# A change to a kernel

A Trainium2 kernel in raw Bass for eight cores. Each change is traced through the code before it is run; then its result is given, and at the end why.

## The inputs

The reference program's inputs, by name, type and shape, before any split over the cores:

~~~text
x: float32 [2, 512, 128]
cond_1024: float32 [2, 128]
L0_cond_w_q: float32 [128, 128]
L0_cond_b_q: float32 [128]
L0_cond_w_k: float32 [128, 128]
L0_cond_b_k: float32 [128]
L0_cond_w_v: float32 [128, 128]
L0_cond_b_v: float32 [128]
L0_cond_w_o: float32 [128, 128]
L0_cond_b_o: float32 [128]
L0_cond_w_f1: float32 [128, 512]
L0_cond_b_f1: float32 [512]
L0_cond_w_f2: float32 [512, 128]
L0_cond_b_f2: float32 [128]
L0_cond_w_ada: float32 [128, 768]
L0_cond_b_ada: float32 [768]
L0_ffn_wqkv: float32 [2, 128, 1536]
L0_ffn_q_scale: float32 [2, 64]
L0_ffn_k_scale: float32 [2, 64]
L0_ffn_wo: float32 [2, 512, 128]
L0_ffn_ln_g: float32 [2, 128]
L0_ffn_ln_b: float32 [2, 128]
L0_ffn_w1: float32 [2, 128, 682]
L0_ffn_b1: float32 [2, 682]
L0_ffn_w2: float32 [2, 341, 128]
L0_ffn_b2: float32 [2, 128]
~~~

## The kernel

This version passes the check below. Parts that the changes do not touch are left out, as marked.

~~~python
import math
from contextlib import ExitStack
import concourse.bass as bass
from concourse import mybir
F32 = mybir.dt.float32
F16 = mybir.dt.float16
BF16 = mybir.dt.bfloat16
I32 = mybir.dt.int32
ALU = mybir.AluOpType
ACT = mybir.ActivationFunctionType
AXX = mybir.AxisListType.X
P = 128
CORES_PER_BATCH = 4
WARM = 14
WIN = 64
QK_SCALE = 8.0
HALO = 2 * (WIN + 2)
EPS = 1e-7
MAX_TANH = 0.99998998641967773438
MAX_ARTANH = 0.5 * math.log((1 + MAX_TANH) / (1 - MAX_TANH))
EXP_SCALE_BITS = 12
RSQRT_MAGIC = 0x5F1A3FF9
RSQRT_A1, RSQRT_B1 = -3.1810379028320312, 2.9611756801605225
RSQRT_A2, RSQRT_B2 = -0.677375078201294, 0.9602981805801392
SMALL_NORM = 1 / 32
SMALL_RATIO = math.atanh(SMALL_NORM) / SMALL_NORM
HEADS, LOCAL_DIM, LOCAL_HEADS, DIM, FF, DEPTH = 16, 64, 8, 128, 512, 2
INNER = LOCAL_DIM * LOCAL_HEADS
HID = int(DIM * 4 * 2 / 3)
HID_CHUNKS = [(c, min(P, HID - c)) for c in range(0, HID, P)]
NH = len(HID_CHUNKS)
GROUPS = HEADS // 4
FF_CHUNKS = FF // P
LOCAL_TILES = 2
WINDOWS = LOCAL_TILES * 2 - 1
QUERIES = WINDOWS * WIN
PACKS = {
# ... lines 38 to 45 left out
def adaln_ffn_kernel(nc, x, ada_pack, eye_pack, pre_pack, post_pack, local_pack, layer_pack, out):
    S, D = x.shape
    T = S // P
    TQ = LOCAL_TILES
    SQ = TQ * P
    H, HD, G = HEADS, D // HEADS, GROUPS
    FC = FF_CHUNKS
    LD, LH = LOCAL_DIM, LOCAL_HEADS
    PAIRS = LH // 2
    HC = HID_CHUNKS
    NW = WINDOWS
    QN = QUERIES
    beta = lambda a, b: math.exp(math.lgamma(a) + math.lgamma(b) - math.lgamma(a + b))
    RATIO = beta(HD / 2, 0.5) / beta(D / 2, 0.5)
    UNITS = [(g, 0, SQ) for g in range(G - 1)] + [(G - 1, t * P, P) for t in range(TQ)]
    NU = len(UNITS)
    NS = NU * T
    with ExitStack() as ctx:
        def sb(name, shape, dt=F32):
            return ctx.enter_context(nc.sbuf_tensor(name, shape, dt))
        bank = ctx.enter_context(nc.psum_tensor("bank", [P, 8, 512], F32))
        def bk(i, n=512, at=0):
            return bank[:, i, at:at + n]
        parts = {}
        def pack(name, key=None):
            fields = PACKS[name]
            room = sb(f"pack_{key or name}", [P, sum(n for _, n in fields)])
            at = 0
            for field, n in fields:
                parts[field if key is None else (field, key)] = room[:, at:at + n]
                at += n
            return room
        ada_room, eye_room, pre_room, post_room, local_room = (pack(n) for n in ("ada", "eye", "pre", "post", "local"))
        layer_room = [pack("layer", l) for l in range(DEPTH)]
        eye_f = parts["eye"]
        w_kvq, b_kvq = parts["w_kvq"], parts["b_kvq"]
        w_ada = parts["w_ada"]
        w_o, b_o = parts["w_o"], parts["b_o"]
        w_f1, b_f1, b_f2 = parts["w_f1"], parts["b_f1"], parts["b_f2"]
        w_f2 = parts["w_f2"].rearrange("p (c n) -> p c n", c=FC)
        rope = [parts[n].rearrange("p (k t) -> p k t", k=2) for n in ("rope_q", "rope_k")]
        scales = parts["scales"].rearrange("p (l k) -> p l k", l=DEPTH)
        gather = parts["gather"].rearrange("p (r m) -> p r m", r=PAIRS)
        spread = parts["spread"].rearrange("p (r m) -> p r m", r=PAIRS)
        pick = parts["pick"].rearrange("p (a n) -> p a n", a=2)
        masks = parts["masks"]
        shift = parts["shift"].rearrange("p (k m) -> p k m", k=3)
        wqkv = [parts["wqkv", l] for l in range(DEPTH)]
        wqk_half = [parts["wqk_half", l] for l in range(DEPTH)]
        wo = [parts["wo", l].rearrange("p (c n) -> p c n", n=D) for l in range(DEPTH)]
        w1 = [parts["w1", l] for l in range(DEPTH)]
        w2 = [parts["w2", l].rearrange("p (c n) -> p c n", n=D) for l in range(DEPTH)]
        b1 = [parts["b1", l].rearrange("p (k c) -> p k c", k=2) for l in range(DEPTH)]
        ln = [parts["ln", l] for l in range(DEPTH)]
        b2 = [parts["b2", l] for l in range(DEPTH)]
        eye_h = sb("eye_h", [P, P], F16)
        eye_b = sb("eye_b", [P, P], BF16)
        mask_b = sb("mask_b", [P, NW, P], BF16)
        ones_col = sb("ones_col", [P, 1])
        warm = sb("warm", [P, P], F16)
        room = sb("room", [P, 9 * 1024])
        def carve(at, pattern, dt=F32, **sizes):
            n = math.prod(sizes.values()) // (4 // mybir.dt.size(dt))
            a = room[:, at[0]:at[0] + n]
            at[0] += n
            return (a if dt == F32 else a.bitcast(dt)).rearrange(f"p ({pattern}) -> p {pattern}", **sizes)
        in_attention, in_layers = [0], [0]
        x_in = sb("x_in", [P, T, D])
        cond_rep = sb("cond_rep", [P, P])
        ada_col = sb("ada_col", [P, 2])
        ada_row = sb("ada_row", [P, 4, D])
        bn6 = sb("bn6", [P, T, 12])
        mean_var = sb("mean_var", [P, T, 2])
        sml = sb("sml", [P, 32, T])
        n_heads = (2 * T + TQ) * H
        n_all = 2 * T + TQ
        root = sb("root", [P, 3, n_heads + n_all])
        xn = sb("xn", [P, T, D])
        hT = sb("hT", [P, S])
        hT_sq = sb("hT_sq", [P, S])
        u_kv = carve(in_attention, "t i h d", t=T, i=2, h=H, d=HD)
        u_q = carve(in_attention, "t h d", t=TQ, h=H, d=HD)
        u_sq = carve(in_attention, "t n", t=T, n=3 * D)
        norm2 = sb("norm2", [P, n_heads + n_all])
        factor = sb("factor", [P, n_heads + n_all])
        k_f = carve(in_attention, "t h d", t=T, h=H, d=HD)
        q_f = carve(in_attention, "t h d", t=TQ, h=H, d=HD)
        k_split = carve(in_attention, "t h i d", F16, t=T, h=H, i=4, d=HD)
        q_split = carve(in_attention, "t h i d", F16, t=TQ, h=H, i=4, d=HD)
        v_aug = sb("v_aug", [P, T, H, 32])
        k_T = sb("k_T", [P, G, S], F16)
        q_pad = sb("q_pad", [P, G, 4, SQ], F16)
        probs = carve(in_attention, "r i n", r=3, i=2, n=512)
        o_raw = sb("o_raw", [P, 2, SQ])
        den_r = sb("den_r", [P, TQ, 4])
        o_tok = sb("o_tok", [P, TQ, H, HD])
        o_T = sb("o_T", [P, SQ])
        a_sb = sb("a_sb", [P, TQ, D])
        w_sb = sb("w_sb", [P, TQ, D])
        junk = sb("junk", [P, 8, D], BF16)
        junk_act = sb("junk_act", [P, 4, D], BF16)
        x_mid = sb("x_mid", [P, TQ, D])
        z_T = sb("z_T", [P, FC, SQ])
        z_sq = sb("z_sq", [P, FC, SQ])
        x_layer = sb("x_layer", [P, DEPTH + 1, TQ, D])
        x_between = sb("x_between", [P, DEPTH, TQ, D])
        hs_T = sb("hs_T", [P, SQ])
        rope_l = [[sb(f"rope_{n}{l}", [P, 2, m]) for n, m in (("q", QN), ("k", SQ))] for l in range(DEPTH)]
        q_terms = carve(in_layers, "r i t", r=PAIRS, i=2, t=QN)
        k_terms = carve(in_layers, "r i t", r=PAIRS, i=2, t=SQ)
        q_sq = carve(in_layers, "r t", r=PAIRS, t=QN)
        k_sq = carve(in_layers, "r t", r=PAIRS, t=SQ)
        k_rot = carve(in_layers, "r t", r=PAIRS, t=SQ)
        qk_norm = sb("qk_norm", [P, 2 * WIN])
        qk_inv = sb("qk_inv", [P, 2 * WIN])
        q_inv = sb("q_inv", [P, NW * PAIRS])
        v_loc = sb("v_loc", [P, NW, LH, LD + 1])
        q_loc = sb("q_loc", [P, PAIRS, QN])
        k_loc = sb("k_loc", [P, PAIRS, SQ])
        less_max = sb("less_max", [P, NW, PAIRS])
        less_logit = sb("less_logit", [P, NW, PAIRS])
        p_loc = sb("p_loc", [P, NW, PAIRS, P])
        pT_loc = sb("pT_loc", [P, NW, PAIRS, P])
        o_den = sb("o_den", [P, NW, PAIRS])
        o_loc = sb("o_loc", [P, NW, PAIRS, LD])
        oT_loc = sb("oT_loc", [P, TQ, 2, 2, P])
        gate_T = sb("gate_T", [P, NH, SQ])
        names = """warm_s x_in_s ada_in eye_in pre_in post_in local_in layer_in_0 layer_in_1 out_s eyes zero_s
        cond_rep_s ada_mm ada_s dve_step ln_num ln_den xn_s xT_mm hT_s hsq_s hn_mm cut_s ucut_s u_pool qkv_mm u_s usq_s head_s v_s kq_f_s high_s split_s late_split_s
        qT_mm kT_mm qT_act qT_dve kT_act kT_dve scores_mm probs_s pv_mm oraw_s oturn_mm otok_s oT_mm oT_s wo_mm asq_s gated_s tanh_in tanh_s a_s
        h2_s h2T_mm h2T_s z_mm z_s zsq_s zn_mm z2_mm x_s rope_s
        lT_mm lT_act lT_dve lk_mm lq_mm lv_mm lksq_s lqsq_s lkterms_s lqterms_s lkrot_s lqrot_s lkn_mm lqn_mm lqkinv_s lkb_mm lkeys_s lpick_mm lqinv_s lv_s lvmid_s
        ls_mm lmax_s lp_s lpT_mm lpT_act lpT_dve lpv_mm lo_s loT_mm loT_s lwo_mm lx1_s lsh_mm lhn_s lhT_mm lhT_act lhT_dve lg_mm la_mm lgate_s lff_s lf2_mm""".split()
        q = {n: ctx.enter_context(nc.semaphore(n)) for n in names}
        ADA, ROW, XT, NORMS = 7, 0, (6, 1), 7
        QKV = (2, 3, 4, 5)
        IDLE = 5
        KT, QT = (0, 2, 4, 5), (6, 7)
        TURN, HEADS_T = 6, 5
        WO, H2T, Z, ZN, Z2 = 7, 4, (0, 1, 2, 3), (6, 7), (4, 5)
        of_tile = [range(4 * t, 4 * t + 4) for t in range(TQ)]
        each = lambda i: [of_tile[t][i] for t in range(TQ)]
        L_HS = (7, 5)
        L_K, L_Q = (0, 1, 2, 3), (4, 6, 5, 7)
        L_KN, L_V, L_KB, L_QI = 0, (1, 2), (4, 5, 6, 7), 3
        W_S, W_PT, W_PV, W_OT = (0, 1, 2), (4, 5, 6), (0, 1, 2), (4, 5, 6)
        W_WO = (W_OT[0], W_OT[2])
        F_GATE, F_HID, F_UP, F_OUT, F_HT = each(0), each(1), each(2), each(2), each(3)
        Q_ACT = ((0, 3), (1, 3), (0, 2))
        def turned_f16(b):
            return bk(b, G * P // 2).bitcast(F16).rearrange("p (g t) -> p g t", g=G)
        def twice(a):
            return a.rearrange("p t h d -> p (t h) d").unsqueeze(2).to_broadcast([P, a.shape[1] * H, 2, HD])
        def four(a):
            return a.rearrange("p t h i d -> p (t h) i d")
        block = ctx.enter_context(nc.Block())
        @block.sync
        def _(sp):
            sp.dma_start(x_in[:, :, :], x.rearrange("(t p) d -> p t d", p=P)).then_inc(q["x_in_s"], 16)
            sp.dma_start(ada_room[:, :], ada_pack).then_inc(q["ada_in"], 16)
            sp.dma_start(eye_room[:, :], eye_pack).then_inc(q["eye_in"], 16)
            sp.dma_start(pre_room[:, :], pre_pack).then_inc(q["pre_in"], 16)
            sp.dma_start(post_room[:, :], post_pack).then_inc(q["post_in"], 16)
            sp.dma_start(local_room[:, :], local_pack).then_inc(q["local_in"], 16)
            for l in range(DEPTH):
                sp.dma_start(layer_room[l][:, :], layer_pack[l]).then_inc(q[f"layer_in_{l}"], 16)
            for t in range(TQ):
                sp.wait_ge(q["x_s"], DEPTH * TQ + t + 1)
                sp.dma_start(out[t * P:(t + 1) * P, :], x_layer[:, DEPTH, t, :]).then_inc(q["out_s"], 16)
            sp.wait_ge(q["out_s"], 16 * TQ)
        @block.gpsimd
        def _(pool):
            pool_v = nc.gpsimd
            pool_v.memset(q_pad[:, :, :, :].rearrange("p g j t -> p (g j t)").bitcast(I32), 0).then_inc(q["zero_s"], 1)
            pool_v.memset(v_aug[:, :, :, :], 0.0).then_inc(q["zero_s"], 1)
            pool.wait_ge(q["zero_s"], 2)
            pool_v.memset(v_aug[:, :, :, HD:HD + 1], RATIO).then_inc(q["zero_s"], 1)
            pool_v.memset(oT_loc[:, 0, :, :, :], 0.0).then_inc(q["zero_s"], 1)
            pool_v.memset(v_loc[:, :, :, LD:LD + 1], 1.0).then_inc(q["zero_s"], 1)
            pool.wait_ge(q["ada_in"], 16)
            pool_v.tensor_copy(cond_rep[:, :], parts["cond"].to_broadcast([P, P])).then_inc(q["cond_rep_s"], 1)
            pool.wait_ge(q["eye_in"], 16)
            pool_v.tensor_copy(eye_h[:, :], eye_f).then_inc(q["eyes"], 1)
            pool_v.tensor_copy(eye_b[:, :], eye_f).then_inc(q["eyes"], 1)
            pool.wait_ge(q["pre_in"], 16)
            for t in range(TQ, T):
                pool.wait_ge(q["ucut_s"], t - TQ + 1)
                to = u_kv[:, t, :, :, :].rearrange("p i h d -> p (i h d)")
                pool_v.tensor_tensor(to, to, b_kvq[:, 0:2 * D], ALU.add).then_inc(q["u_pool"], 1)
            pool.wait_ge(q["zero_s"], 3)
            pool.wait_ge(q["head_s"], 1)
            kv_f = factor[:, 0:2 * T * H].rearrange("p (t i h) -> p t i h", t=T, i=2)
            for t in range(T):
                pool_v.tensor_tensor(v_aug[:, t, :, 0:HD], u_kv[:, t, 1, :, :],
                                     kv_f[:, t, 1, :].unsqueeze(2).to_broadcast([P, H, HD]), ALU.mult).then_inc(q["v_s"], 1)
            pool.wait_ge(q["high_s"], 3)
            ks = four(k_split[:, T // 2:])
            pool_v.tensor_tensor(ks[:, :, 1:4:2, :], twice(k_f[:, T // 2:]), ks[:, :, 0:3:2, :], ALU.subtract).then_inc(q["late_split_s"], 1)
            pool.wait_ge(q["local_in"], 16)
            for l in range(DEPTH):
                for x in range(2):
                    for k in range(2):
                        pool_v.tensor_scalar(rope_l[l][x][:, k, :], rope[x][:, k, :], scales[:, l, 2 * x + k:2 * x + k + 1], None,
                                             ALU.mult).then_inc(q["rope_s"], 1)
            for l in range(DEPTH):
                for r in range(PAIRS):
                    pool.wait_ge(q["lkterms_s"], l * PAIRS + r + 1)
                    pool_v.tensor_tensor(k_rot[:, r, :], k_terms[:, r, 0, :], k_terms[:, r, 1, :], ALU.add).then_inc(q["lkrot_s"], 1)
                for r in range(PAIRS):
                    pool.wait_ge(q["lqterms_s"], l * PAIRS + r + 1)
                    pool_v.tensor_tensor(q_loc[:, r, :], q_terms[:, r, 0, :], q_terms[:, r, 1, :], ALU.add).then_inc(q["lqrot_s"], 1)
                for t in range(TQ):
                    half = slice(WIN, P) if t == 0 else slice(0, WIN)
                    pool.wait_ge(q["lqrot_s"], (l + 1) * PAIRS)
                    pool.wait_ge(q["lv_s"], l * TQ + t + 1)
                    pool_v.tensor_copy(v_loc[half, 1, :, 0:LD], v_loc[half, 2 * t, :, 0:LD]).then_inc(q["lvmid_s"], 1)
        @block.tensor
        def _(pe):
            mm, tr = nc.tensor.matmul, nc.tensor.transpose
            def stay_awake(spare, n):
                for _ in range(n):
                    mm(bk(spare), warm[:, :], warm[:, :].unsqueeze(1).to_broadcast([P, 4, P]), start=True, stop=True)
            pe.wait_ge(q["warm_s"], 1)
            stay_awake(QKV[0], WARM)
            pe.wait_ge(q["ada_in"], 16)
            for k in range(2):
                last = mm(bank[:, ADA, k:k + 1], w_ada[:, k * D:(k + 1) * D], parts["cond"], start=True, stop=True)
            last.then_inc(q["ada_mm"], 1)
            pe.wait_ge(q["cond_rep_s"], 1)
            mm(bk(ROW), cond_rep[:, :], w_ada[:, 2 * D:6 * D], start=True, stop=True).then_inc(q["ada_mm"], 1)
            stay_awake(QKV[0], 6)
            pe.wait_ge(q["eye_in"], 16)
            for t in range(T):
                pe.wait_ge(q["xn_s"], t + 1)
                tr(bank[:, XT[t // 2], t % 2 * P:(t % 2 + 1) * P], xn[:, t, :], eye_f).then_inc(q["xT_mm"], 1)
            pe.wait_ge(q["pre_in"], 16)
            def project_in(t):
                pe.wait_ge(q["hT_s"], t // 2 + 1)
                n = 3 * D if t < TQ else 2 * D
                mm(bk(QKV[t], n), hT[:, t * P:(t + 1) * P], w_kvq[:, 0:n], start=True, stop=True).then_inc(q["qkv_mm"], 1)
            project_in(0)
            for i, half in enumerate((1, 0)):
                pe.wait_ge(q["hsq_s"], i + 1)
                for t in range(half * T // 2, (half + 1) * T // 2):
                    last = mm(bank[:, NORMS, 16 + t:17 + t], hT_sq[:, t * P:(t + 1) * P], ones_col[:, :], start=True, stop=True)
            last.then_inc(q["hn_mm"], 1)
            for t in range(1, T):
                project_in(t)
            for step, n in ((1, 6), (TQ, 21)):
                pe.wait_ge(q["u_s"], step)
                stay_awake(XT[0], n)
            pe.wait_ge(q["head_s"], 1)
            stay_awake(XT[0], 10)
            pe.wait_ge(q["eyes"], 1)
            for split, to, n, done in ((q_split, QT, TQ, "qT_mm"), (k_split, KT, T, "kT_mm")):
                for t in range(n):
                    if t < T // 2:
                        pe.wait_ge(q["split_s"], 1 if split is q_split else 2)
                    else:
                        pe.wait_ge(q["late_split_s"], 1)
                    for g in range(G):
                        last = tr(bank[:, to[t], :].bitcast(F16)[:, g * P:(g + 1) * P],
                                  split[:, t, 4 * g:4 * g + 4, :, :].rearrange("p a b c -> p (a b c)"), eye_h[:, :])
                    last.then_inc(q[done], 1)
                stay_awake(XT[1], 2 if split is q_split else 4)
            def scores(n):
                u, kt = divmod(n, T)
                g, first, width = UNITS[u]
                if n == 0:
# ... lines 315 to 339 left out
            def turn(u):
                pe.wait_ge(q["oraw_s"], u + 1)
                for at in range(0, UNITS[u][2], P):
                    last = tr(bk(TURN, P, at), o_raw[:, u % 2, at:at + P], eye_f)
                last.then_inc(q["oturn_mm"], 1)
            def heads_T(t):
                pe.wait_ge(q["otok_s"], NU - TQ + t + 1)
                tr(bk(HEADS_T, P, t * P), o_tok[:, t, :, :].rearrange("p h d -> p (h d)"), eye_f).then_inc(q["oT_mm"], 1)
            def project(t):
                pe.wait_ge(q["oT_s"], t + 1)
                mm(bk(WO, P, t * P), o_T[:, t * P:(t + 1) * P], w_o, start=False, stop=True, skip_group_check=True).then_inc(q["wo_mm"], 1)
            for n in range(NS + 4):
                if n < NS:
                    scores(n)
                if n == 1:
                    pe.wait_ge(q["post_in"], 16)
                    for t in range(TQ):
                        mm(bk(WO, P, t * P), eye_f, b_o, start=(t == 0), stop=False, skip_group_check=True)
# ... lines 358 to 379 left out
            def z_out(c):
                pe.wait_ge(q["z_s"], c + 1)
                for t in range(TQ):
                    last = mm(bk(Z2[t], D), z_T[:, c, t * P:(t + 1) * P], w_f2[:, c, :], start=(c == 0), stop=(c == FC - 1))
                return last
            def z_norm(c):
                pe.wait_ge(q["zsq_s"], c + 1)
                for t in range(TQ):
                    last = mm(bk(ZN[t], 1), z_sq[:, c, t * P:(t + 1) * P], ones_col[:, :], start=(c == 0), stop=(c == FC - 1))
                return last
# ... lines 390 to 400 left out
            def tokens_T(l, t):
                pe.wait_ge(q["x_s"], l * TQ + t + 1)
                x_l = x_layer[:, l]
                mm(bk(L_HS[t], P)[0:64], x_l[:, t, 0:64], eye_f, start=True, stop=True, skip_group_check=True)
                last = mm(bk(L_HS[t], P)[64:P], x_l[:, t, 64:D], shift[:, t, :], start=True, stop=(t == 0), skip_group_check=True)
                if t:
                    last = mm(bk(L_HS[t], P)[64:P], x_l[:, t - 1, 64:D], shift[:, 2, :], start=False, stop=True, skip_group_check=True)
                last.then_inc(q["lT_mm"], 1)
            def keys(l, r):
                if r == 0:
                    pe.wait_ge(q[f"layer_in_{l}"], 16)
                    pe.wait_ge(q["lT_act"], l + 1)
                    pe.wait_ge(q["lT_dve"], l + 1)
                for i, w in enumerate((wqkv, wqk_half)):
                    last = mm(bk(L_K[r], SQ, i * SQ), w[l][:, INNER + r * P:INNER + (r + 1) * P], hs_T[:, :], start=True, stop=True)
                last.then_inc(q["lk_mm"], 1)
            def queries(l, r):
                for i, w in enumerate((wqkv, wqk_half)):
                    last = mm(bk(L_Q[r], QN, i * QN), w[l][:, r * P:(r + 1) * P], hs_T[:, WIN:SQ], start=True, stop=True)
                last.then_inc(q["lq_mm"], 1)
            def values(l, t):
                pe.wait_ge(q["lkterms_s"], l * PAIRS + L_K.index(L_V[t]) + 1)
                mm(bk(L_V[t]), hs_T[:, t * P:(t + 1) * P], wqkv[l][:, 2 * INNER:], start=True, stop=True).then_inc(q["lv_mm"], 1)
# ... lines 424 to 447 left out
            def query_scales(l):
                pe.wait_ge(q["lkterms_s"], l * PAIRS + L_K.index(L_QI) + 1)
                for a in range(2):
                    last = mm(bank[WIN * a:WIN * a + WIN, L_QI, 0:NW * PAIRS], qk_inv[:, WIN:2 * WIN], pick[:, a, :],
                              start=True, stop=True, skip_group_check=True)
                last.then_inc(q["lpick_mm"], 1)
            def window_mask(l, j):
                if l == 0 and j == 0:
                    pe.wait_ge(q["eyes"], 3)
                if j:
                    pe.wait_ge(q["lv_s"], l * TQ + L_V.index(W_S[j]) + 1)
                mm(bk(W_S[j]), eye_b[:, :], mask_b[:, j, :].unsqueeze(1).to_broadcast([P, PAIRS, P]), start=True, stop=False)
# ... lines 460 to 468 left out
            def window_transpose(l, j):
                for r in range(PAIRS):
                    pe.wait_ge(q["lp_s"], (l * NW + j) * PAIRS + r + 1)
                    last = tr(bank[:, W_PT[j], r * P:(r + 1) * P], p_loc[:, j, r, :], eye_f)
                last.then_inc(q["lpT_mm"], 1)
# ... lines 474 to 488 left out
            def window_out(l, j):
                pe.wait_ge(q["lo_s"], l * NW + j + 1)
                for r in range(2):
                    last = tr(bank[:, W_OT[j], r * P:(r + 1) * P],
                              o_loc[:, j, 2 * r:2 * r + 2, :].rearrange("p r d -> p (r d)"), eye_f)
                last.then_inc(q["loT_mm"], 1)
            def tile_out(l, t):
                pe.wait_ge(q["loT_s"], l * NW + 2 * t + 1)
                for c in range(4):
                    last = mm(bk(W_WO[t], P, 3 * P), oT_loc[:, t, c // 2, c % 2, :], wo[l][:, c, :],
                              start=(c == 0), stop=(c == 3), skip_group_check=True)
                last.then_inc(q["lwo_mm"], 1)
            def shifted(l, t):
                pe.wait_ge(q["lx1_s"], l * TQ + t + 1)
                x_b = x_between[:, l]
                last = mm(bk(F_UP[t], 64), shift[:, t, :], x_b[:, t, 64:D], start=True, stop=(t == 0), skip_group_check=True)
                if t:
                    last = mm(bk(F_UP[t], 64), shift[:, 2, :], x_b[:, t - 1, 64:D], start=False, stop=True, skip_group_check=True)
                last.then_inc(q["lsh_mm"], 1)
            def norm_T(l, t):
                pe.wait_ge(q["lhn_s"], l * TQ + t + 1)
                tr(bk(F_HT[t], P), xn[:, t, :], eye_f).then_inc(q["lhT_mm"], 1)
            def up(l, t, to, at, done):
                pe.wait_ge(q[("lhT_act", "lhT_dve")[t]], l + 1)
                for c, (c0, cn) in enumerate(HC):
                    last = mm(bank[0:cn, to[t], c * P:(c + 1) * P], w1[l][:, at + c0:at + c0 + cn], hT[:, t * P:(t + 1) * P], start=True, stop=True)
                last.then_inc(q[done], 1)
            def down(l, t):
                for c, (c0, cn) in enumerate(HC):
                    pe.wait_ge(q["lff_s"], (l * TQ + t) * NH + c + 1)
                    last = mm(bk(F_OUT[t], D, SQ), gate_T[0:cn, c, t * P:(t + 1) * P], w2[l][0:cn, c, :], start=(c == 0), stop=(c == NH - 1))
                last.then_inc(q["lf2_mm"], 1)
            pe.wait_ge(q["local_in"], 16)
            for l in range(DEPTH):
                tokens_T(l, 0)
# ... lines 524 to 564 left out
        def _(act):
            ac = nc.scalar.activation
            def logs(step, n):
                act.wait_ge(q["ln_num"], step)
                ac(sml[:, 2, 0:n], sml[:, 0, 0:n], ACT.Ln, bias=ones_col[:, 0:1], scale=1.0)
                ac(sml[:, 3, 0:n], sml[:, 0, 0:n], ACT.Ln, bias=ones_col[:, 0:1], scale=-1.0).then_inc(q["ln_den"], 1)
            def tanh(step):
                act.wait_ge(q["tanh_in"], step)
                ac(sml[:, 9, 0:TQ], sml[:, 8, 0:TQ], ACT.Tanh).then_inc(q["tanh_s"], 1)
# ... lines 574 to 597 left out
            for half in range(T // 2):
                ts_ = slice(2 * half, 2 * half + 2)
                act.wait_ge(q["kq_f_s"], 2 + half)
                ac(four(k_split[:, ts_])[:, :, 0:3:2, :], twice(k_f[:, ts_]), ACT.Copy).then_inc(q["high_s"], 1)
            act.wait_ge(q["zero_s"], 1)
            for t, j in Q_ACT:
                act.wait_ge(q["qT_mm"], t + 1)
# ... lines 605 to 632 left out
            def key_squares(l, r):
                act.wait_ge(q["lk_mm"], l * PAIRS + r + 1)
                ac(k_sq[:, r, :], bk(L_K[r], SQ), ACT.Square).then_inc(q["lksq_s"], 1)
            def query_squares(l, r):
                act.wait_ge(q["lq_mm"], l * PAIRS + r + 1)
                ac(q_sq[:, r, :], bk(L_Q[r], QN), ACT.Square).then_inc(q["lqsq_s"], 1)
            def values(l, t):
                act.wait_ge(q["lv_mm"], l * TQ + t + 1)
                ac(v_loc[:, 2 * t, :, 0:LD], bk(L_V[t]).rearrange("p (h d) -> p h d", d=LD), ACT.Copy).then_inc(q["lv_s"], 1)
            def window_exp(l, j):
                act.wait_ge(q["lqinv_s"], l + 1)
                act.wait_ge(q["lmax_s"], l * NW + j + 1)
                to = p_loc[:, j, :, :].rearrange("p r (k c) -> p r k c", k=2)
                if j % 2 == 1:
                    to = to[:, :, ::-1, :]
                S4 = bk(W_S[j]).rearrange("p (r k c) -> p r k c", r=PAIRS, k=2)
                for r in range(PAIRS):
                    ac(to[:, r], S4[:, r], ACT.Exp, bias=less_logit[:, j, r:r + 1],
                       scale=q_inv[:, j * PAIRS + r:j * PAIRS + r + 1]).then_inc(q["lp_s"], 1)
            def window_probs_T(l, j):
                act.wait_ge(q["lpT_mm"], l * NW + j + 1)
                ac(pT_loc[:, j, :, :].rearrange("p r c -> p (r c)"), bk(W_PT[j]), ACT.Copy).then_inc(q["lpT_act"], 1)
            def window_out_T(l, j):
                act.wait_ge(q["loT_mm"], l * NW + j + 1)
                w = j + 1
                ac(oT_loc[:, w // 2, :, :, (w % 2) * WIN:(w % 2 + 1) * WIN],
                   bk(W_OT[j], 2 * P).rearrange("p (r a c) -> p r a c", r=2, a=2), ACT.Copy).then_inc(q["loT_s"], 1)
            def norm_T(l, t):
                act.wait_ge(q["lhT_mm"], l * TQ + t + 1)
                ac(hT[:, t * P:(t + 1) * P], bk(F_HT[t], P), ACT.Identity, scale=ln[l][:, 0:1], bias=ln[l][:, 1:2]).then_inc(q["lhT_act"], 1)
            def gate(l, t):
                act.wait_ge(q["lg_mm"], l * TQ + t + 1)
                for c, (c0, cn) in enumerate(HC):
                    ac(gate_T[0:cn, c, t * P:(t + 1) * P], bank[0:cn, F_GATE[t], c * P:(c + 1) * P], ACT.Gelu,
                       bias=b1[l][0:cn, 1, c:c + 1]).then_inc(q["lgate_s"], 1)
            act.wait_ge(q["zero_s"], 5)
            for l in range(DEPTH):
                act.wait_ge(q["lT_mm"], l * TQ + 1)
                ac(hs_T[:, 0:P], bk(L_HS[0], P), ACT.Copy).then_inc(q["lT_act"], 1)
                for r in range(PAIRS):
                    key_squares(l, r)
                for r in range(PAIRS):
                    query_squares(l, r)
                if l:
                    nc.scalar.preload_act_table(ACT.Exp)
                values(l, 0)
                values(l, 1)
                window_exp(l, 0)
                window_exp(l, 1)
                window_exp(l, 2)
                window_probs_T(l, 2)
                for j in range(NW):
                    window_out_T(l, j)
                nc.scalar.preload_act_table(ACT.Gelu)
                norm_T(l, 0)
                gate(l, 0)
                gate(l, 1)
        @block.vector
        def _(dve):
            v = nc.vector
            chain = [0]
            def mark(ins):
                chain[0] += 1
                ins.then_inc(q["dve_step"], 1)
                return chain[0]
            def after(step):
                dve.wait_ge(q["dve_step"], step)
            def link(ins):
                after(mark(ins))
            def tt(o, a, b, op):
                link(v.tensor_tensor(o, a, b, op))
            def ts(o, a, s1, op0, s2=None, op1=ALU.bypass):
                link(v.tensor_scalar(o, a, s1, s2, op0, op1))
            def stt(o, a, sc, b, op0, op1):
                link(v.scalar_tensor_tensor(o, a, sc, b, op0, op1))
            def rsqrt_parts(y, a, meanwhile=()):
                n = math.prod(a.shape[1:])
                like = a.shape[1:]
                f, u, w = (root[:, i, 0:n] if len(like) == 1 else root[:, i, 0:n].rearrange("p (k t) -> p k t", k=like[0]) for i in range(3))
                ts(y.bitcast(I32), a.bitcast(I32), -0.5, ALU.mult, float(RSQRT_MAGIC), ALU.add)
                if n == TQ:
                    for t in range(TQ):
                        last = v.scalar_tensor_tensor(f[:, t:t + 1], y[:, t:t + 1], y[:, t:t + 1], a[:, t:t + 1], ALU.mult, ALU.mult)
                    link(last)
                else:
                    tt(f, y, y, ALU.mult)
                    tt(f, f, a, ALU.mult)
                for step in meanwhile:
                    step()
                v.scalar_tensor_tensor(u, f, RSQRT_A1, f, ALU.add, ALU.mult)
                stt(w, f, RSQRT_A2, f, ALU.add, ALU.mult)
                return u, w
            def rsqrt(y, a, meanwhile=()):
                u, w = rsqrt_parts(y, a, meanwhile)
                stt(u, u, RSQRT_B1, y, ALU.add, ALU.mult)
                stt(y, w, RSQRT_B2, u, ALU.add, ALU.mult)
            def rsqrt_times(y, a, by, meanwhile=()):
                u, w = rsqrt_parts(y, a, meanwhile)
                v.scalar_tensor_tensor(u, u, RSQRT_B1, y, ALU.add, ALU.mult)
                stt(w, w, RSQRT_B2, by, ALU.add, ALU.mult)
                tt(y, u, w, ALU.mult)
            def cut(y, a, signal=None):
                u, w = rsqrt_parts(y, a)
                v.scalar_tensor_tensor(u, u, RSQRT_B1, y, ALU.add, ALU.mult)
                ts(w, w, RSQRT_B2, ALU.add, MAX_ARTANH, ALU.mult)
                if a.shape[1] == TQ:
                    for t in range(TQ):
                        last = v.scalar_tensor_tensor(y[:, t:t + 1], u[:, t:t + 1], w[:, t:t + 1], ones_col[:, :], ALU.mult, ALU.min)
                    link(last)
                else:
                    tt(y, u, w, ALU.mult)
                    v.tensor_scalar(y, y, 1.0, None, ALU.min).then_inc(q[signal], 1)
                    dve.wait_ge(q[signal], 1)
            def moments(src, n, written=None):
                steps = []
                for t in range(n):
                    if written:
                        after(written[t])
                    steps.append(mark(v.bn_stats(bn6[:, t, 0:6], src[:, t, :])))
                for t in range(n):
                    after(steps[t])
                    steps[t] = mark(v.bn_aggr(mean_var[:, t, :], bn6[:, t, 0:6]))
                return steps
            def inverse_std(n, step, moments_at, meanwhile=None):
                r = lambda k: sml[:, k, 0:n]
                K = 2 * SMALL_RATIO
                for t in range(n):
                    after(moments_at[t])
                    m = mean_var[:, t, 0:1]
                    last = v.scalar_tensor_tensor(sml[:, 0, t:t + 1], m, m, mean_var[:, t, 1:2], ALU.mult, ALU.add)
                link(last)
                v.tensor_scalar(r(13), r(0), float(D), None, ALU.mult)
                v.tensor_scalar(r(6), r(0), float(D), SMALL_NORM ** 2, ALU.mult, ALU.min)
                ts(r(1), r(0), float(D), ALU.mult, SMALL_NORM ** 2, ALU.max)
                series = (lambda: v.scalar_tensor_tensor(r(6), r(6), 3.75, r(6), ALU.add, ALU.mult),)
                rsqrt_times(r(4), r(1), r(1), series)
                v.tensor_scalar(r(6), r(6), -4 / 45 * K, K, ALU.mult, ALU.add)
                v.tensor_scalar(r(0), r(4), MAX_TANH, None, ALU.min).then_inc(q["ln_num"], 1)
                dve.wait_ge(q["ln_num"], step)
                tt(r(6), r(6), r(0), ALU.mult)
                stt(r(6), r(6), 1e-6, r(6), ALU.mult, ALU.mult)
                if meanwhile:
                    meanwhile()
                dve.wait_ge(q["ln_den"], step)
                tt(r(5), r(2), r(3), ALU.subtract)
                tt(r(4), r(5), r(5), ALU.mult)
                for t in range(n):
                    last = v.tensor_scalar(sml[:, 1, t:t + 1], sml[:, 4, t:t + 1], mean_var[:, t, 1:2], sml[:, 6, t:t + 1], ALU.mult, ALU.add)
                link(last)
                rsqrt_times(r(4), r(1), r(5))
            v.memset(warm[:, :], 1.0).then_inc(q["warm_s"], 1)
            v.memset(ones_col[:, :], 1.0)
            dve.wait_ge(q["x_in_s"], 16)
            moments_at = moments(x_in, T)
            def adaln_columns():
                dve.wait_ge(q["ada_mm"], 1)
                tt(ada_col[:, :], bk(ADA, 2), parts["b_ada"][:, 0:2], ALU.add)
                v.tensor_scalar(ada_col[:, 1:2], ada_col[:, 1:2], 1.0, None, ALU.add).then_inc(q["ada_s"], 1)
            inverse_std(T, 1, moments_at)
            for t in range(T):
                v.tensor_scalar(xn[:, t, :], x_in[:, t, :], mean_var[:, t, 0:1], sml[:, 4, t:t + 1], ALU.subtract, ALU.mult).then_inc(q["xn_s"], 1)
            adaln_columns()
            dve.wait_ge(q["ada_s"], 1)
            for half in range(2):
                dve.wait_ge(q["xT_mm"], (half + 1) * T // 2)
                if half:
                    dve.wait_ge(q["hsq_s"], 1)
                v.tensor_scalar(hT[:, half * S // 2:(half + 1) * S // 2], bk(XT[half], S // 2), ada_col[:, 1:2], ada_col[:, 0:1],
                                ALU.mult, ALU.add).then_inc(q["hT_s"], 1)
            dve.wait_ge(q["ada_mm"], 2)
            dve.wait_ge(q["pre_in"], 16)
            tt(ada_row[:, :, :].rearrange("p k d -> p (k d)"), bk(ROW), parts["b_row"], ALU.add)
            v.tensor_scalar(ada_row[:, 2, :], ada_row[:, 2, :], 1.0, None, ALU.add)
            dve.wait_ge(q["hn_mm"], 1)
            ts(sml[:, 6, :], bk(NORMS, T, 16), EPS * EPS, ALU.max)
            cut(sml[:, 7, :], sml[:, 6, :], "cut_s")
            norms = lambda a: a[:, 0:n_heads]
            kv2 = norm2[:, 0:2 * T * H].rearrange("p (t i h) -> p t i h", t=T, i=2)
            q2 = norm2[:, 2 * T * H:n_heads].rearrange("p (t h) -> p t h", t=TQ)
            def head_squares(t):
                dve.wait_ge(q["usq_s"], t + 1)
                last = v.tensor_reduce(kv2[:, t, :, :].rearrange("p i h -> p (i h)"), u_sq[:, t, 0:2 * D].rearrange("p (h d) -> p h d", d=HD), AXX, ALU.add)
                if t < TQ:
                    last = v.tensor_reduce(q2[:, t, :], u_sq[:, t, 2 * D:].rearrange("p (h d) -> p h d", d=HD), AXX, ALU.add)
                return last
            for t in range(TQ):
                dve.wait_ge(q["qkv_mm"], t + 1)
                f = sml[:, 7, t:t + 1]
                if t < TQ:
                    v.scalar_tensor_tensor(u_q[:, t, :, :].rearrange("p h d -> p (h d)"), bk(QKV[t], D, 2 * D), f, b_kvq[:, 2 * D:], ALU.mult, ALU.add)
                v.scalar_tensor_tensor(u_kv[:, t, :, :, :].rearrange("p i h d -> p (i h d)"), bk(QKV[t], 2 * D), f, b_kvq[:, 0:2 * D],
                                       ALU.mult, ALU.add).then_inc(q["u_s"], 1)
            for t in range(T):
                last = head_squares(t)
            link(last)
            link(v.tensor_reduce(norm2[:, n_heads:], norm2[:, 0:n_heads].rearrange("p (i h) -> p i h", h=H), AXX, ALU.add))
            ts(norm2[:, :], norm2[:, :], EPS * EPS, ALU.max)
            rsqrt(factor[:, :], norm2[:, :])
            ts(factor[:, n_heads:], factor[:, n_heads:], RATIO * MAX_ARTANH, ALU.mult, RATIO, ALU.min)
            hf = factor[:, 0:n_heads].rearrange("p (i h) -> p i h", h=H)
            v.scalar_tensor_tensor(hf, hf, MAX_ARTANH, factor[:, n_heads:].unsqueeze(2).to_broadcast([P, n_all, H]),
                                   ALU.mult, ALU.min).then_inc(q["head_s"], 1)
            dve.wait_ge(q["head_s"], 1)
            kv_f = factor[:, 0:2 * T * H].rearrange("p (t i h) -> p t i h", t=T, i=2)
            q_ff = factor[:, 2 * T * H:n_heads].rearrange("p (t h) -> p t h", t=TQ)
            v.scalar_tensor_tensor(q_f[:, :, :, :].rearrange("p t h d -> p (t h) d"), u_q[:, :, :, :].rearrange("p t h d -> p (t h) d"),
                                   2.0 ** EXP_SCALE_BITS, q_ff.rearrange("p t h -> p (t h)").unsqueeze(2).to_broadcast([P, TQ * H, HD]),
                                   ALU.mult, ALU.mult).then_inc(q["kq_f_s"], 1)
            for half in range(T // 2):
                for t in (2 * half, 2 * half + 1):
                    last = v.scalar_tensor_tensor(k_f[:, t, :, :], u_kv[:, t, 0, :, :], 2.0 ** EXP_SCALE_BITS,
                                                  kv_f[:, t, 0, :].unsqueeze(2).to_broadcast([P, H, HD]), ALU.mult, ALU.mult)
                last.then_inc(q["kq_f_s"], 1)
            dve.wait_ge(q["high_s"], 1)
            qs = four(q_split)
            v.tensor_tensor(qs[:, :, 2:4, :], twice(q_f), qs[:, :, 0:2, :], ALU.subtract).then_inc(q["split_s"], 1)
            dve.wait_ge(q["high_s"], 2)
            ks = four(k_split[:, 0:2])
            v.tensor_tensor(ks[:, :, 1:4:2, :], twice(k_f[:, 0:2]), ks[:, :, 0:3:2, :], ALU.subtract).then_inc(q["split_s"], 1)
            dve.wait_ge(q["zero_s"], 1)
            def turned_queries(t):
                dve.wait_ge(q["qT_mm"], t + 1)
                for j in range(4):
                    if (t, j) not in Q_ACT:
                        rows = slice(32 * j, 32 * j + 32)
                        last = v.tensor_copy(q_pad[rows, :, j, t * P:(t + 1) * P], turned_f16(QT[t])[rows])
                last.then_inc(q["qT_dve"], 1)
            for t in range(TQ):
                turned_queries(t)
            for t in range(1, T):
                dve.wait_ge(q["kT_mm"], t + 1)
                v.tensor_copy(k_T[:, :, t * P:(t + 1) * P], turned_f16(KT[t])).then_inc(q["kT_dve"], 1)
            dve.wait_ge(q["local_in"], 16)
            v.tensor_copy(mask_b[:, :, :].rearrange("p w c -> p (w c)"), masks).then_inc(q["eyes"], 1)
            def heads_T(t):
                dve.wait_ge(q["oT_mm"], t + 1)
                v.tensor_copy(o_T[:, t * P:(t + 1) * P], bk(HEADS_T, P, t * P)).then_inc(q["oT_s"], 1)
            for u, (g, first, width) in enumerate(UNITS):
                if u == NU - 1:
                    heads_T(0)
                dve.wait_ge(q["pv_mm"], (u + 1) * T)
                if u >= 2:
                    dve.wait_ge(q["oturn_mm"], u - 1)
                v.tensor_copy(o_raw[:, u % 2, 0:width], bk(4 + u % 2, width)).then_inc(q["oraw_s"], 1)
                dve.wait_ge(q["oturn_mm"], u + 1)
                tiles = slice(first // P, (first + width) // P)
                results = bk(TURN, width).rearrange("p (t j e) -> p t j e", j=4, e=32)
                over = den_r[:, tiles, :]
                link(v.reciprocal(over, results[:, :, :, HD]))
                v.tensor_tensor(o_tok[:, tiles, 4 * g:4 * g + 4, :], results[:, :, :, 0:HD],
                                over.unsqueeze(3).to_broadcast([P, width // P, 4, HD]), ALU.mult).then_inc(q["otok_s"], 1)
            heads_T(1)
            def mobius_step(a, i_gate, x_old, x_new, step, signal=None):
                r = lambda k: sml[:, k, 0:TQ]
                for t in range(TQ):
                    if step == 2:
                        dve.wait_ge(q["a_s"], t + 1)
                    v.tensor_tensor(w_sb[:, t, :], a[:, t, :], ada_row[:, i_gate, :], ALU.mult).then_inc(q["gated_s"], 1)
                for t in range(TQ):
                    dve.wait_ge(q["gated_s"], (step - 1) * TQ + t + 1)
                    for i, (k, b) in enumerate(((11, w_sb[:, t, :]), (12, x_old[:, t, :]))):
                        last = v.tensor_tensor_reduce(out=junk[:, 2 * t + i, :], in0=w_sb[:, t, :], in1=b, scale=1.0, scalar=0.0,
                                                      op0=ALU.mult, op1=ALU.add, accum_out=sml[:, k, t:t + 1])
                link(last)
# ... lines 897 to 919 left out
                after(of_w)
                terms = [mark(v.tensor_scalar(w_sb[:, t, :], w_sb[:, t, :], col(15, t), None, ALU.mult)) for t in range(TQ)]
                after(under)
                ts(r(18), r(18), EPS, ALU.max)
# ... lines 924 to 929 left out
                for t in range(TQ):
                    after(sums[t])
                    last = v.tensor_scalar(x_new[:, t, :], w_sb[:, t, :], col(20, t), None, ALU.mult)
                    if signal:
                        last.then_inc(q[signal], 1)
# ... lines 935 to 937 left out
            dve.wait_ge(q["wo_mm"], TQ)
            x_mid_at = mobius_step(bk(WO, SQ).rearrange("p (t d) -> p t d", d=D), 0, x_in, x_mid, 1)
            moments_at = moments(x_mid, TQ, x_mid_at)
            def centre():
                for t in range(TQ):
                    v.scalar_tensor_tensor(xn[:, t, :], x_mid[:, t, :], mean_var[:, t, 0:1], ada_row[:, 2, :], ALU.subtract, ALU.mult)
            inverse_std(TQ, 2, moments_at, centre)
            shifted = [mark(v.scalar_tensor_tensor(xn[:, t, :], xn[:, t, :], sml[:, 4, t:t + 1], ada_row[:, 1, :], ALU.mult, ALU.add))
                       for t in range(TQ)]
# ... lines 947 to 953 left out
            for t in range(TQ):
                v.tensor_scalar(xn[:, t, :], xn[:, t, :], sml[:, 7, t:t + 1], None, ALU.mult).then_inc(q["h2_s"], 1)
            for c in range(FC):
                dve.wait_ge(q["z_mm"], c + 1)
                v.tensor_scalar(z_T[:, c, :], bk(Z[c], SQ), b_f1[:, c:c + 1], None, ALU.add).then_inc(q["z_s"], 1)
            dve.wait_ge(q["zn_mm"], 1)
            ts(sml[:, 6, 0:TQ], bank[:, ZN[0]:ZN[-1] + 1, 0], EPS * EPS, ALU.max)
# ... lines 961 to 966 left out
            def done(t, ins):
                step_of[t] = mark(ins)
            def ready(t):
                after(step_of[t])
            scratch = lambda t, i, n: root[:, i, WIN * t:WIN * t + n]
            def guess(t, y, a):
                ready(t)
                done(t, v.tensor_scalar(y.bitcast(I32), a.bitcast(I32), -0.5, float(RSQRT_MAGIC), ALU.mult, ALU.add))
            def quadratics(t, n):
                ready(t)
                f, u, w = (scratch(t, i, n) for i in range(3))
                v.scalar_tensor_tensor(u, f, RSQRT_A1, f, ALU.add, ALU.mult)
                done(t, v.scalar_tensor_tensor(w, f, RSQRT_A2, f, ALU.add, ALU.mult))
            def first_quadratic(t, y, n):
                ready(t)
                u = scratch(t, 1, n)
                done(t, v.scalar_tensor_tensor(u, u, RSQRT_B1, y, ALU.add, ALU.mult))
            def second_quadratic(t, y, n):
                ready(t)
                done(t, v.scalar_tensor_tensor(y, scratch(t, 2, n), RSQRT_B2, scratch(t, 1, n), ALU.add, ALU.mult))
            def second_tokens(l):
                dve.wait_ge(q["lT_mm"], (l + 1) * TQ)
                v.tensor_copy(hs_T[:, P:SQ], bk(L_HS[1], P)).then_inc(q["lT_dve"], 1)
            def key_terms(l, r):
                dve.wait_ge(q["lksq_s"], l * PAIRS + r + 1)
                v.tensor_tensor(k_terms[:, r, :, :], bk(L_K[r]).rearrange("p (i t) -> p i t", i=2), rope_l[l][1][:, :, :],
                                ALU.mult).then_inc(q["lkterms_s"], 1)
            def query_terms(l, r):
                dve.wait_ge(q["lqsq_s"], l * PAIRS + r + 1)
                v.tensor_tensor(q_terms[:, r, :, :], bk(L_Q[r], 2 * QN).rearrange("p (i t) -> p i t", i=2), rope_l[l][0][:, :, :],
                                ALU.mult).then_inc(q["lqterms_s"], 1)
            def square_of_guess(t, y, n):
                ready(t)
                done(t, v.tensor_tensor(scratch(t, 0, n), y, y, ALU.mult))
            def miss_of_guess(t, a, n):
                ready(t)
                done(t, v.tensor_tensor(scratch(t, 0, n), scratch(t, 0, n), a, ALU.mult))
            def lengths(l):
                n = 2 * WIN
                dve.wait_ge(q["lkn_mm"], l + 1)
                dve.wait_ge(q["lqn_mm"], l + 1)
                done(0, v.tensor_scalar(qk_norm[:, :], bk(L_KN, n), 1e-24, None, ALU.max))
                guess(0, qk_inv[:, :], qk_norm[:, :])
                square_of_guess(0, qk_inv[:, :], n)
# ... lines 1011 to 1015 left out
            def query_scales(l):
                dve.wait_ge(q["lpick_mm"], l + 1)
                v.tensor_copy(q_inv[:, :], bk(L_QI, NW * PAIRS)).then_inc(q["lqinv_s"], 1)
            def unit_keys(l, c):
                dve.wait_ge(q["lkb_mm"], l + 1)
                dve.wait_ge(q["lkrot_s"], (l + 1) * PAIRS)
                at = slice(c * WIN, (c + 1) * WIN)
                v.tensor_tensor(k_loc[:, :, at], k_rot[:, :, at], bk(L_KB[c], PAIRS * WIN).rearrange("p (r t) -> p r t", r=PAIRS),
                                ALU.mult).then_inc(q["lkeys_s"], 1)
            def window_max(l, j):
                dve.wait_ge(q["ls_mm"], l * NW + j + 1)
                S4 = bk(W_S[j]).rearrange("p (r c) -> p r c", r=PAIRS)
                link(v.tensor_reduce(less_max[:, j, :], S4, AXX, ALU.max, negate=True))
                dve.wait_ge(q["lqinv_s"], l + 1)
                v.tensor_tensor(less_logit[:, j, :], less_max[:, j, :], q_inv[:, j * PAIRS:(j + 1) * PAIRS], ALU.mult).then_inc(q["lmax_s"], 1)
            def window_probs_T(l, j):
                dve.wait_ge(q["lpT_mm"], l * NW + j + 1)
                v.tensor_copy(pT_loc[:, j, :, :].rearrange("p r c -> p (r c)"), bk(W_PT[j])).then_inc(q["lpT_dve"], 1)
            def window_normalise(l, j):
                dve.wait_ge(q["lpv_mm"], l * NW + j + 1)
                O4 = bk(W_PV[j], PAIRS * (LD + 1)).rearrange("p (r d) -> p r d", r=PAIRS)
                link(v.reciprocal(o_den[:, j, :], O4[:, :, LD]))
                v.tensor_tensor(o_loc[:, j, :, :], O4[:, :, 0:LD], o_den[:, j, :].unsqueeze(2).to_broadcast([P, PAIRS, LD]),
                                ALU.mult).then_inc(q["lo_s"], 1)
            col = lambda k, t: sml[:, k, t:t + 1]
            def add_attention(l, t):
                dve.wait_ge(q["lwo_mm"], l * TQ + t + 1)
                v.tensor_tensor(x_between[:, l, t, :], x_layer[:, l, t, :], bk(W_WO[t], P, 3 * P), ALU.add).then_inc(q["lx1_s"], 1)
            def early_features(l, t):
                dve.wait_ge(q["lx1_s"], l * TQ + t + 1)
                v.bn_stats(bn6[:, t, 0:6], x_between[:, l, t, 0:64])
                v.tensor_copy(xn[:, t, 0:64], x_between[:, l, t, 0:64])
            def late_features(l, t):
                dve.wait_ge(q["lsh_mm"], l * TQ + t + 1)
                done(t, v.bn_stats(bn6[:, t, 6:12], bk(F_UP[t], 64)))
            def moments_of(t):
                ready(t)
                done(t, v.bn_aggr(mean_var[:, t, :], bn6[:, t, :]))
                v.tensor_copy(xn[:, t, 64:D], bk(F_UP[t], 64))
            def variance(t):
                ready(t)
                done(t, v.tensor_scalar(col(1, t), mean_var[:, t, 1:2], 1e-5, None, ALU.add))
            def miss(t):
                ready(t)
                done(t, v.scalar_tensor_tensor(scratch(t, 0, 1), col(5, t), col(5, t), col(1, t), ALU.mult, ALU.mult))
            def centre_and_scale(l, t):
                ready(t)
                v.tensor_scalar(xn[:, t, :], xn[:, t, :], mean_var[:, t, 0:1], col(5, t), ALU.subtract, ALU.mult).then_inc(q["lhn_s"], 1)
            def residual(l, t):
                to = x_layer[:, l + 1, t, :]
                done(t, v.tensor_tensor(to, x_between[:, l, t, :], b2[l], ALU.add))
                if l == DEPTH - 1:
                    ready(t)
                    done(t, v.tensor_tensor(to, to, x_in[:, t, :], ALU.add))
            def gated(l, t):
                dve.wait_ge(q["la_mm"], l * TQ + t + 1)
                for c, (c0, cn) in enumerate(HC):
                    dve.wait_ge(q["lgate_s"], (l * TQ + t) * NH + c + 1)
                    to = gate_T[0:cn, c, t * P:(t + 1) * P]
                    v.scalar_tensor_tensor(to, bank[0:cn, F_HID[t], c * P:(c + 1) * P], b1[l][0:cn, 0, c:c + 1], to,
                                           ALU.add, ALU.mult).then_inc(q["lff_s"], 1)
            def add_feed_forward(l, t):
                ready(t)
                to = x_layer[:, l + 1, t, :]
                dve.wait_ge(q["lf2_mm"], l * TQ + t + 1)
                v.tensor_tensor(to, to, bk(F_OUT[t], D, SQ), ALU.add).then_inc(q["x_s"], 1)
# ... lines 1082 to 1130 left out
def _constants(first, S):
# ... lines 1132 to 1136 left out
    t = np.arange(first, first + n).astype(f)
    fr = (t[:, None] * inv[None, :]).astype(f)
    fr = np.concatenate([fr, fr], -1)
    base = (half + f(0.4 * LOCAL_DIM)) / f(1.4 * LOCAL_DIM)
    power = (t - S // 2) / f(WIN // 2)
    sc = (base[None, :] ** power[:, None]).astype(f)
    sc = np.concatenate([sc, sc], -1)
    cos, sin = np.cos(fr).astype(f), np.sin(fr).astype(f)
    sign = np.concatenate([-np.ones(LOCAL_DIM // 2, f), np.ones(LOCAL_DIM // 2, f)])
    by_dim = lambda a: np.tile(a.astype(f).T, (2, 1))
    rope_k = np.concatenate([by_dim(cos / sc), by_dim(sign * sin / sc)], 1)
    rope_q = np.concatenate([by_dim((cos * sc)[WIN:]), by_dim((sign * sin * sc)[WIN:])], 1)
    i = np.arange(P)[:, None] % WIN
    c = np.arange(P)[None, :]
    start = [first + j * WIN for j in range(WINDOWS)]
    masks = [np.where((c >= i) & (c <= i + WIN) & ((s + c >= 0) | (s + WIN + i < 0)), f(0), f(-1e30)) for s in start]
# ... lines 1153 to 1165 left out
        for to in range(1, P):
# ... lines 1167 to 1169 left out
def _pack(name, fields):
    import numpy as np
    return np.ascontiguousarray(np.concatenate([np.asarray(fields[field]).reshape(P, n) for field, n in PACKS[name]], 1))
def kernel(**inputs):
# ... lines 1174 to 1179 left out
    B, S, D = x.shape
# ... lines 1181 to 1198 left out
    for l in range(DEPTH):
# ... lines 1200 to 1206 left out
        scales += [np.tile(s, 2) for s in (qs, swap(qs), ks, swap(ks))]
# ... lines 1208 to 1224 left out
    args = [nc.dram_tensor(f"in_{n}", maps[0][n].shape, _mybir.dt.from_np(maps[0][n].dtype), kind="ExternalInput").ap()
            for n in ("x", "ada", "eye", "pre", "post", "local", "layer")]
    args.append(nc.dram_tensor("out_0", (n_local, D), _mybir.dt.float32, kind="ExternalOutput").ap())
# ... lines 1228 to 1232 left out
~~~

## The check

Each version is built for the chip and then run in the instruction-level simulator with its race detector on. The run must end, and the outputs must be finite and agree with the reference within bounds. A version can fail by a data race, a semaphore race, a deadlock, NaN or inf, wrong values, a read of memory that it has not written, or a refusal by the build. The simulator fills memory that was never written with NaN and refuses most reads of bytes that still belong to an earlier tile.

## Change 1, to the kernel above

~~~diff
--- before.py
+++ after.py
@@ -170,7 +170,7 @@
         o_loc = sb("o_loc", [P, NW, PAIRS, LD])
         oT_loc = sb("oT_loc", [P, TQ, 2, 2, P])
         gate_T = sb("gate_T", [P, NH, SQ])
-        names = """warm_s x_in_s ada_in eye_in pre_in post_in local_in layer_in_0 layer_in_1 out_s eyes zero_s
+        names = """warm_s x_in_0 x_in_1 x_in_2 x_in_3 ada_in eye_in pre_in post_in local_in layer_in_0 layer_in_1 out_s eyes zero_s
         cond_rep_s ada_mm ada_s dve_step ln_num ln_den xn_s xT_mm hT_s hsq_s hn_mm cut_s ucut_s u_pool qkv_mm u_s usq_s head_s v_s kq_f_s high_s split_s late_split_s
         qT_mm kT_mm qT_act qT_dve kT_act kT_dve scores_mm probs_s pv_mm oraw_s oturn_mm otok_s oT_mm oT_s wo_mm asq_s gated_s tanh_in tanh_s a_s
         h2_s h2T_mm h2T_s z_mm z_s zsq_s zn_mm z2_mm x_s rope_s
@@ -201,7 +201,8 @@
         block = ctx.enter_context(nc.Block())
         @block.sync
         def _(sp):
-            sp.dma_start(x_in[:, :, :], x.rearrange("(t p) d -> p t d", p=P)).then_inc(q["x_in_s"], 16)
+            for t in range(T):
+                sp.dma_start(x_in[:, t, :], x[t * P:(t + 1) * P, :]).then_inc(q[f"x_in_{t}"], 16)
             sp.dma_start(ada_room[:, :], ada_pack).then_inc(q["ada_in"], 16)
             sp.dma_start(eye_room[:, :], eye_pack).then_inc(q["eye_in"], 16)
             sp.dma_start(pre_room[:, :], pre_pack).then_inc(q["pre_in"], 16)
@@ -743,11 +744,13 @@
                     tt(y, u, w, ALU.mult)
                     v.tensor_scalar(y, y, 1.0, None, ALU.min).then_inc(q[signal], 1)
                     dve.wait_ge(q[signal], 1)
-            def moments(src, n, written=None):
+            def moments(src, n, written=None, arrived=None):
                 steps = []
                 for t in range(n):
                     if written:
                         after(written[t])
+                    if arrived:
+                        dve.wait_ge(arrived[t], 16)
                     steps.append(mark(v.bn_stats(bn6[:, t, 0:6], src[:, t, :])))
                 for t in range(n):
                     after(steps[t])
@@ -782,8 +785,7 @@
                 rsqrt_times(r(4), r(1), r(5))
             v.memset(warm[:, :], 1.0).then_inc(q["warm_s"], 1)
             v.memset(ones_col[:, :], 1.0)
-            dve.wait_ge(q["x_in_s"], 16)
-            moments_at = moments(x_in, T)
+            moments_at = moments(x_in, T, arrived=[q[f"x_in_{t}"] for t in range(T)])
             def adaln_columns():
                 dve.wait_ge(q["ada_mm"], 1)
                 tt(ada_col[:, :], bk(ADA, 2), parts["b_ada"][:, 0:2], ALU.add)
~~~

### Trace

1. The hunks, in the diff's order.
 - Names: `x_in_s` goes, and `x_in_0` to `x_in_3` come, a net three more semaphores.
 - Sync engine: one load of `x_in[:, :, :]` becomes T loads of `x_in[:, t, :]`, each on its own semaphore.
 - `moments`: a new argument `arrived`, with a wait before each `bn_stats`.
 - Vector engine start: `dve.wait_ge(q["x_in_s"], 16)` goes, and the first `moments` call passes four semaphores.

2. Does the name list match T? The list is fixed at four, while both loops run to T. `project_in(t)` indexes `QKV[t]` for every t below T, and QKV is (2, 3, 4, 5). `KT[t]` likewise has four entries, so T cannot exceed 4, and a T below 4 would merely leave names unused. The `hT` loop fills two halves from `XT`, two banks of two tiles each, which agrees with T = 4. Thus `q[f"x_in_{t}"]` resolves for t = 0, 1, 2, 3.

3. Are there enough semaphores? The six name lines hold roughly 120 names after the change. The Trainium skill's overview gives 256 hardware semaphores per NeuronCore; some of them are reserved. Three more fit.

4. Do the four loads write the bytes that the one load wrote? The old source pattern `"(t p) d -> p t d"` puts row t·128 + p at `x_in[p, t, :]`. The new source `x[t * P:(t + 1) * P, :]` gives rows 0–127, 128–255, 256–383, 384–511, and the destination slice is `[128, 128]` at free offset t·128. Row t·128 + p lands at `[p, t, :]` in both. Both sides are fp32 and two-dimensional with 128 partitions outermost, and the last dimension is contiguous, 512 bytes. The name `x` inside the sync function is the kernel argument; the `for x in range(2)` belongs to the Pool function and is local there. The destinations are disjoint, so the unordered completion of the four loads matters to no byte.

5. Can a wait be met by another transfer's increments? The skill's DMA page warns that two transfers sharing one semaphore can satisfy a count early. Here `x_in_0` receives 16 from load 0 only, and so on to `x_in_3` from load 3. Each wait asks for 16, the full increment, so each one means that its own tile has landed.

6. The vector trips by hand. The first call has `written=None` and a non-empty `arrived`.
 - t = 0: wait `x_in_0` ≥ 16, `bn_stats` of tile 0 into `bn6[:, 0, 0:6]`, `dve_step` becomes 1.
 - t = 2: wait `x_in_2` ≥ 16, `bn_stats`, `dve_step` becomes 3.
 - t = 3: wait `x_in_3` ≥ 16, `bn_stats`, `dve_step` becomes 4.
 The second loop then does `after(steps[t])` with 1, 2, 3, 4 and issues `bn_aggr`, steps 5 to 8. The wait stands directly before the read of `src[:, t, :]` in every trip, and the marks count exactly as before.

7. Could the later call be hurt? `moments(x_mid, TQ, x_mid_at)` leaves `arrived` at None, so its path is unchanged: it waits on `after(written[t])` and reads `x_mid`.

8. Which other readers of `x_in` leaned on the removed wait? On the vector engine the printed ones are the `xn` write after `inverse_std`, the first `mobius_step` with `x_old=x_in`, and the last-layer `residual`. All come later in the vector program than the `x_in_3` wait, and the vector engine has by then passed all four waits. No printed line on another engine reads `x_in`. `mobius_step` is partly left out, as are stretches of the scalar program; nothing is assumed about them. No printed line still names `x_in_s`.

9. Does removing the single wait expose `warm` or `ones_col`? Both memsets stay ahead of everything. The PE waits on `warm_s` ≥ 1 for `warm`. The scalar engine's use of `ones_col` as bias comes after `ln_num`, which the vector engine raises much later than the memset, behind all the marked steps. The old wait concerned only the load.

10. Can the engines wait for ever? The sync engine issues the four loads first, with no wait before them, and each raises its semaphore unconditionally. The pack loads follow on the same queue, also without waits; their semaphores and counts are untouched. The vector waits therefore have producers that depend on nothing.

11. Weighing: no fault was found. The riskiest new access is `bn_stats` reading tile 3 while earlier tiles are already being processed; `dve.wait_ge(arrived[t], 16)` with its dedicated semaphore closes it. The forecast is that the version passes.

Verdict before the run: it passes the check (chance of passing: 96 in 100).

### Result

The version passed the check. It also gave the right result on a Trainium2 chip.

## Why change 1 passed

A near version failed with a semaphore race:

~~~text
SemaphoreRace: DVE (I-1334) waits for semaphore $101 x_in_s >= 16, which can be met by SP (I-52) (incremented it to 16) and also by SP (I-55) (incremented it to 64): on hardware the wait may pass after either.
~~~

From that version to this one:

~~~diff
--- before.py
+++ after.py
@@ -171,5 +171,5 @@
         oT_loc = sb("oT_loc", [P, TQ, 2, 2, P])
         gate_T = sb("gate_T", [P, NH, SQ])
-        names = """warm_s x_in_s ada_in eye_in pre_in post_in local_in layer_in_0 layer_in_1 out_s eyes zero_s
+        names = """warm_s x_in_0 x_in_1 x_in_2 x_in_3 ada_in eye_in pre_in post_in local_in layer_in_0 layer_in_1 out_s eyes zero_s
         cond_rep_s ada_mm ada_s dve_step ln_num ln_den xn_s xT_mm hT_s hsq_s hn_mm cut_s ucut_s u_pool qkv_mm u_s usq_s head_s v_s kq_f_s high_s split_s late_split_s
         qT_mm kT_mm qT_act qT_dve kT_act kT_dve scores_mm probs_s pv_mm oraw_s oturn_mm otok_s oT_mm oT_s wo_mm asq_s gated_s tanh_in tanh_s a_s
@@ -203,5 +203,5 @@
         def _(sp):
             for t in range(T):
-                sp.dma_start(x_in[:, t, :], x[t * P:(t + 1) * P, :]).then_inc(q["x_in_s"], 16)
+                sp.dma_start(x_in[:, t, :], x[t * P:(t + 1) * P, :]).then_inc(q[f"x_in_{t}"], 16)
             sp.dma_start(ada_room[:, :], ada_pack).then_inc(q["ada_in"], 16)
             sp.dma_start(eye_room[:, :], eye_pack).then_inc(q["eye_in"], 16)
@@ -751,5 +751,5 @@
                         after(written[t])
                     if arrived:
-                        dve.wait_ge(arrived, 16 * (t + 1))
+                        dve.wait_ge(arrived[t], 16)
                     steps.append(mark(v.bn_stats(bn6[:, t, 0:6], src[:, t, :])))
                 for t in range(n):
@@ -786,5 +786,5 @@
             v.memset(warm[:, :], 1.0).then_inc(q["warm_s"], 1)
             v.memset(ones_col[:, :], 1.0)
-            moments_at = moments(x_in, T, arrived=q["x_in_s"])
+            moments_at = moments(x_in, T, arrived=[q[f"x_in_{t}"] for t in range(T)])
             def adaln_columns():
                 dve.wait_ge(q["ada_mm"], 1)
~~~

The riskiest point is the `bn_stats` of the first `moments` call, which can now run while later tiles are still in flight. It reads tile t of `x_in`, so its wait must mean that this tile has landed. `.then_inc(q[f"x_in_{t}"], 16)` together with `dve.wait_ge(arrived[t], 16)` ensures that: only load t raises that semaphore, by 16 in all.

The near version put all four loads on `x_in_s` and waited for `16 * (t + 1)`. The message shows the wait for 16 (trip t = 0), which can be met by SP I-52 (raising it to 16) or by I-55 (raising it to 64). These are likely the loads of tiles 0 and 3, since four loads of 16 total 64. Increments from a later load can fill the count before tile 0 has landed. By the same rule the waits for 32 and 48 are unsound; the message does not name them. The wait for 64 needs every increment.

The Trainium skill's DMA page states the rule: one semaphore per in-flight slot, because a DMA runs on up to 16 engines that finish independently. The message states its consequence for this wait. Before the change, one load and one wait for 16 on `x_in_s` were safe.

The trace in hindsight. The forecast was right. Step 5 decided it: each semaphore gets 16 from one load, so no other load can meet the wait. Step 3 is false in "roughly 120 names after the change": the six lines hold 15, 23, 20, 10, 21 and 22 names, 111 in all, up from 108. The conclusion stands: the version passed. Step 2's T = 4 agrees with the message's 64, which is four loads of 16. Steps 4, 6 and 7 recount correctly: 512 bytes per partition, and `dve_step` 1 to 4, then 5 to 8. Step 8 left the unprinted parts of `mobius_step` and the scalar program open; the pass settles that doubt for the simulator, and the correct chip result agrees.

To carry over. When one DMA load is split into several whose consumers start as each piece lands, check that each in-flight piece has its own semaphore. A rising threshold on a shared one, while it is below the total of the pieces in flight, does not say which piece has arrived.
